# A change to a kernel

A Trainium2 kernel in raw Bass. Each change is traced through the code before it is run; then its result is given, and at the end why.

## The inputs

From the reference program:

~~~python
kernel_name = 'mk_vit_tower_d1_tok_img768_r4_e8acd8'
~~~

The reference program's inputs, by name, type and shape:

~~~text
x: float32 [64, 3, 224, 224]
L0_tok_freq_weight_h: float32 [16]
L0_tok_freq_weight_w: float32 [9]
L0_tok_proj_w: float32 [192, 432]
L0_tok_proj_b: float32 [192]
L0_tok_cls_token: float32 [1, 1, 192]
L0_tok_position_embeddings: float32 [1, 197, 192]
L0_attn_A_re: float32 [192, 64]
L0_attn_A_im: float32 [192, 64]
L0_attn_B_mat: float32 [192, 64]
L0_attn_C_mat: float32 [192, 64]
L0_attn_delta: float32 [192]
L0_ffn_router_w: float32 [192, 8]
L0_ffn_w_gate: float32 [8, 192, 192]
L0_ffn_w_up: float32 [8, 192, 192]
L0_ffn_w_down: float32 [8, 192, 192]
L0_ffn_ws_gate: float32 [192, 768]
L0_ffn_ws_up: float32 [192, 768]
L0_ffn_ws_down: float32 [768, 192]
L0_ffn_sg_w: float32 [192, 1]
L0_ffn_sg_b: float32 [1]
~~~

## The kernel

This version passes the check below. Parts that the changes do not touch are left out, as marked.

~~~python
from contextlib import ExitStack
import numpy as np
import concourse.bass as bass
from concourse import mybir
F32 = mybir.dt.float32
F16 = mybir.dt.float16
U32 = mybir.dt.uint32
ALU = mybir.AluOpType
ACT = mybir.ActivationFunctionType
B, C, IMG, P = 64, 3, 224, 16
SIDE = IMG // P
NPATCH = SIDE * SIDE
HALF = NPATCH // 2
SEQ = NPATCH + 1
D = 192
# ... lines 16 to 19 left out
NST = 64
E, HE, HS = 8, 192, 768
# ... lines 22 to 39 left out
RW = SKIP + 1 + HALF + TC
# ... lines 41 to 43 left out
BT, NT = 512, 4
LAST_NT = 3
NBLK = NTOK // BT + 1
CLASS_TILE = LAST_NT - 1
NSH = HS // 128
# ... lines 49 to 51 left out
W_EXPERT = 4 * HE + 2 * D
W_COLS = W_SHARED + E * W_EXPERT
UNIT = BT
# ... lines 55 to 62 left out
NU = 60
NLATE = 5
NOW = NBLK - NLATE
PACE = [5, 5, 4] * ((NBLK - 1) // 3) + [8]
XR = 8
# ... lines 68 to 74 stand in the diff
        for s in range(P):
            q = ((-r) % P, (-s) % P)
            if q == (r, s):
                selfs.append((r, s))
            elif (r, s) < q:
                pairs.append(((r, s), q))
    first = [p for p, _ in pairs] + selfs[:2]
    second = [q for _, q in pairs] + selfs[:2]
# ... lines 83 to 137 left out
def clear_corners(nc, tile, done):
    for first, last, width in ((32, 64, TC - 32), (64, HALF, TC - 64)):
        nc.vector.memset(tile[first:last, :, :, width:TC], 0.0).then_inc(done, 1)
def load_toeplitz(queue, pairs, tile, n, landed):
    at, step = n * CG * RW, (2 * RW, CG // 2)
    for first, last, width in BANDS:
        queue.dma_start(tile[first:last, :, :, 0:width].rearrange("p q c t w -> p (q c) (t w)"),
                        bass.AP(pairs.tensor, at + 2 * (SKIP + 1 + first),
                                [(2, last - first), step, (1, 2 * width)])).then_inc(landed, 16)
    queue.dma_start(tile[HALF:HALF + 1].rearrange("p q c t w -> p (q c) (t w)"),
                    bass.AP(pairs.tensor, at + 2 * SKIP, [(RW * D, 1), step, (1, 2 * TC)])).then_inc(landed, 16)
def embed(nc, io, outer, u, area, taps, pairs, resid, cls, consts, early_in, corners, row_out, yc, uc, k0, spare, weights):
    with ExitStack() as ctx:
        def sb(name, shape, dt=F32):
            return ctx.enter_context(nc.sbuf_tensor(name, shape, dt))
        def sem(name):
            return outer.enter_context(nc.semaphore(name))
# ... lines 155 to 207 left out
        s = {name: sem(name) for name in names}
        x_in = [sem(f"x_in{i}") for i in range(NSLOT)]
        e_in = [sem(f"e_in{i}") for i in range(2)]
# ... lines 211 to 384 left out
        def tensor(pe):
# ... lines 386 to 395 left out
            def tap_products(g, m):
                half, n = divmod((g - KG) * GI + m, NCG // 2)
                part = slice(half * NST, (half + 1) * NST)
# ... lines 399 to 441 left out
            def step(ins):
                n[0] += 1
                ins.then_inc(s["vector_done"], 1)
                dve.wait_ge(s["vector_done"], n[0])
# ... lines 446 to 627 left out
        return {"sync": sync, "tensor": tensor, "scalar": scalar, "gpsimd": gpsimd, "vector": vector, "sems": s,
                "class_rows": class_rows, "class_products": class_products, "rows_stored": rows_stored}
def mix(nc, outer, embedded, u, area, pairs, early_in, corners, row_out, spare, io, weights):
    with ExitStack() as ctx:
        def sb(name, shape, dt=F32):
            return ctx.enter_context(nc.sbuf_tensor(name, shape, dt))
        def sem(name):
            return outer.enter_context(nc.semaphore(name))
# ... lines 636 to 642 left out
        t_in = [sem(f"t_in{i}") for i in range(NTAP)]
        conv0, conv1, y0, y1 = (sem(n) for n in ("conv0", "conv1", "y0", "y1"))
        u_ready, out_done = embedded["sems"]["u_ready"], embedded["sems"]["out_done"]
        def channel(n, q, c):
            return n // HG * DH + q * DQ + n % HG * CQ + c
        def sync(sp):
            def load(n):
                if n < HG:
                    load_toeplitz(sp, pairs, early[n % NEARLY], n, early_in[n % NEARLY])
                else:
                    load_toeplitz(sp, pairs, t[n % NTAP], n, t_in[n % NTAP])
# ... lines 654 to 666 left out
        def tensor(pe):
            pe.wait_ge(u_ready, NG + 1)
            pe.wait_ge(out_done, 16 * 2)
            for n in range(NCG):
# ... lines 671 to 683 left out
                for bank, done in enumerate((conv0, conv1)):
# ... lines 685 to 695 left out
                    last.then_inc(done, 1)
# ... lines 697 to 727 left out
        def done(queue):
# ... lines 729 to 740 left out
def load_weights(queue, io, weights, n):
    at, width = weight_pieces()[n]
    queue.dma_start(weights["stage"][n % 2][:, 0:width], io["w_all"][:, at:at + width]).then_inc(weights["in"][n % 2], 16)
def load_constants(nc, io, ctx):
    def sb(name, shape, dt=F32):
        return ctx.enter_context(nc.sbuf_tensor(name, shape, dt))
    k = {"w_r": sb("wrf", [128, 2, E + 1]),
# ... lines 748 to 753 left out
         "in": ctx.enter_context(nc.semaphore("const_in"))}
    return k
def feed_forward(nc, io, embedded, mixing, sums, row_out, weights, resid, cls, routed, parts, out, consts):
    with ExitStack() as ctx:
        t = {"w": [ctx.enter_context(nc.sbuf_tensor(f"ffn_w_{n}", [128, W_COLS], F16)) for n in ("hi", "lo")],
             "ident": consts["ident"],
             "units": ctx.enter_context(nc.sbuf_tensor("units", [128, 2, NU], U32)),
             "expert": ctx.enter_context(nc.sbuf_tensor("expert", [128, NU], F32)),
             "pairs": ctx.enter_context(nc.sbuf_tensor("pairs", [128, 1], U32)),
             "xt": [ctx.enter_context(nc.sbuf_tensor(f"xt{i}", [128, 3, BT], F16)) for i in range(XR)],
# ... lines 764 to 770 stand in the diff
        block = ctx.enter_context(nc.Block())
# ... lines 772 to 832 left out
def shared_expert(nc, io, outer, sems, t, mixing, row_out, weights, resid, cls, routed, out, consts):
    with ExitStack() as ctx:
        def sb(name, shape, dt=F32):
            return ctx.enter_context(nc.sbuf_tensor(name, shape, dt))
        def sem(name):
            return outer.enter_context(nc.semaphore(name))
# ... lines 839 to 843 left out
        ones = sb("ones", [128, 128], F16)
# ... lines 845 to 853 left out
        stage = weights["stage"]
# ... lines 855 to 890 left out
        over = stage[0][:, table_at:table_at + E * NBLK].rearrange("p (e b) -> p e b", e=E)
        units = sb("units_of", [128, E])
        table_at += E * NBLK
        starts = stage[0][:, table_at:table_at + (E + 1) * E].rearrange("p (a e) -> p a e", e=E)
        start = sb("start", [128, E + 1])
        jump = sb("jump", [128, E + 1])
        ge, gj = (stage[1][:, i * NU * (E + 1):(i + 1) * NU * (E + 1)].rearrange("p (u e) -> p u e", u=NU)
# ... lines 898 to 904 stand in the diff
        hf = [sb(f"hf{i}", [128, BT]) for i in range(2)]
# ... lines 906 to 911 left out
        px16 = [psx[:, i].bitcast(F16) for i in range(2)]
# ... lines 913 to 923 stand in the diff
        def schedule(body):
            at = 0
            for p, n in enumerate(PACE):
                body(p, at, n)
                at += n
            assert at == NSH * NOW
        def turn(p):
            return 2 if p and PACE[p - 1] == 4 else 1
        def sync(sp):
            def load(b, q):
                n = patch_tiles(b)
                for half in range(2):
                    at = 1 + half * HALF + b * NT
                    sp.dma_start(hin[q][half * B:(half + 1) * B, 0:n],
                                 resid.rearrange("(b l) d -> b l d", l=SEQ)[:, at:at + n]).then_inc(s[f"rows_in{q}"], 16)
# ... lines 939 to 947 left out
            sp.dma_start(t["class"][:], cls[0:1].to_broadcast([128, D])).then_inc(s["class_in"], 16)
            stage_in(2)
            stage_in(3)
            for b in range(NBLK - 2):
                sp.wait_ge(s["h2_ready"], b + 1)
                load(b + 2, b % 2)
                if b + 2 == NBLK - 1:
                    sp.dma_start(hin[b % 2][:, CLASS_TILE], cls[1:2].to_broadcast([128, D])).then_inc(s["class_in"], 16)
# ... lines 956 to 961 left out
            sp.wait_ge(s["units_ready"], 1)
# ... lines 963 to 972 left out
            for q in range(NR):
                sp.wait_ge(s[f"sent{q}"], 32 * sum(tiles(b) for b in range(q, NBLK, NR)))
        def tensor(pe):
            def transposes(b, nt):
                pe.wait_ge(s["xlo_ready"], b + 1)
                for c in range(3):
                    if c == 2 and b:
                        pe.wait_ge(s["ranks_read"], b)
# ... lines 981 to 983 left out
                    if c:
                        last.then_inc(s["xt_ps"], 1)
            def router(b, nt):
                pe.wait_ge(s["xt_0"], b + 1)
                pe.wait_ge(s["xt_a"], b + 1)
# ... lines 989 to 994 left out
                last.then_inc(s["lg_ps"], 1)
# ... lines 996 to 1004 left out
            def up(c):
                b, m = divmod(c, NSH)
                if c >= 2:
                    pe.wait_ge(s["hf_ready"], c - 1)
                for k, (ps, done) in enumerate(((psg, "g_ps"), (psu, "u_ps"))):
# ... lines 1010 to 1014 left out
                    last.then_inc(s[done], 1)
            def down(c):
                b, m = divmod(c, NSH)
                pe.wait_ge(s["hl_ready"], c + 1)
                for t in range(NT):
                    if m == 0 and t % 2 == 0 and b:
                        pe.wait_ge(s["out_ready"], 2 * (b - 1) + t // 2 + 1)
# ... lines 1022 to 1028 left out
                last.then_inc(s["down"], 1)
# ... lines 1030 to 1035 left out
            def body(p, at, n):
                for i in range(n):
                    c = at + i
                    up(c)
                    if i == turn(p):
                        ranks(p)
                    if c == 2:
                        pe.wait_ge(s["stage_lo"], 4)
                    if c >= 2:
                        down(c - 2)
                    if i == 2 and p + 1 < NBLK:
                        transposes(p + 1, tiles(p + 1))
                    if i == 3 and p + 1 < NBLK:
                        router(p + 1, tiles(p + 1))
# ... lines 1050 to 1052 left out
        def scalar(act):
# ... lines 1054 to 1104 left out
            def body(p, at, n):
                r = p + 1
                for i in range(n):
                    c = at + i
                    silu(c)
                    if c:
                        high(c - 1)
                    if i == 0 and r < NBLK:
                        normal(r, tiles(r))
                        x_high(r, tiles(r))
                    if i == 1:
                        tanh(p, tiles(p))
                    if i == 2 and r < NBLK:
                        x_out(r, tiles(r))
                    if i == 3 and staged_at(p):
                        stage_high(staged_at(p))
            schedule(body)
            high(NSH * NOW - 1)
        def gpsimd(pool):
# ... lines 1124 to 1144 left out
            def send(b, t):
                q = b % NR
                if t == 0:
                    pool.wait_ge(s["slots_ready"], b + 1)
                    if b == NBLK - 1:
                        pool.wait_ge(s["near"], 16 * E)
                    if b:
                        pool.wait_ge(s["carried"], b)
                    nc.gpsimd.tensor_tensor(carry[:], eps[:, 0], eps[:, 0], ALU.add).then_inc(s["carried"], 1)
                for k in range(2):
                    nc.gpsimd.indirect_dma_start(
                        out=routed[:, :], out_offset=bass.IndirectOffsetOnAxis(ap=slot[q][:, k, t:t + 1], axis=0),
                        in_=rows_w[q][:, t, :], in_offset=None, bounds_check=XROWS - 1,
                        oob_is_err=False).then_inc(s[f"sent{q}"], 16)
# ... lines 1159 to 1162 left out
            def body(p, at, n):
                a = p + 2
                if p == FILLED:
                    pool.wait_ge(s["stage_lo"], len(pieces))
                    nc.gpsimd.memset(fill.bitcast(F32), 0.0).then_inc(s["fill_ready"], 1)
                send(p, 0)
                send(p, 1)
                if a < NBLK:
                    rstd(a, tiles(a))
                send(p, 2)
                if a < NBLK:
                    x_low(a, tiles(a))
                if tiles(p) == NT:
                    send(p, 3)
            schedule(body)
        def vector(dve):
# ... lines 1179 to 1181 left out
            nc.vector.tensor_tensor(wr[1][:], wrf[:], wr[0][:], ALU.subtract).then_inc(s["wr_ready"], 1)
# ... lines 1183 to 1204 left out
            def step(ins, b, k):
                ins.then_inc(s["route"], 1)
                dve.wait_ge(s["route"], ROUTE * b + k)
            def logits(b, q, nt):
                dve.wait_ge(s["lg_ps"], b + 1)
# ... lines 1210 to 1216 left out
                nc.vector.tensor_tensor(z[:, 0:nt, 0:1], m8[:, 0:nt, 0:1], m8[:, 0:nt, 1:2],
                                        ALU.subtract).then_inc(s["route"], 1)
# ... lines 1219 to 1234 left out
            def read_ranks(b, nt):
# ... lines 1236 to 1239 left out
                nc.vector.tensor_tensor(base[:], base[:], psx[:, 1, 384 + NT * E:384 + (NT + 1) * E],
                                        ALU.add).then_inc(s["ranks_read"], 1)
                if b == NBLK - 2:
                    dve.wait_ge(s["ranks_read"], b + 1)
                    nc.vector.tensor_copy(base_u[:], base[:]).then_inc(s["units_ready"], 1)
            def slots(b, nt):
                q = b % NR
                dve.wait_ge(s["th_ready"], b + 1)
# ... lines 1248 to 1250 left out
                last.then_inc(s["route"], 1)
# ... lines 1252 to 1261 left out
                dve.wait_ge(s["route"], ROUTE * b + 9)
# ... lines 1263 to 1270 left out
                if b >= NR:
                    dve.wait_ge(s[f"sent{q}"], SENT * (b // NR))
                nc.vector.tensor_copy(slot[q][:, :, 0:nt], slotf[:, :, 0:nt]).then_inc(s["slots_ready"], 1)
            def unit_table():
                k = [1]
                def step(ins):
                    k[0] += 1
                    ins.then_inc(s["table"], 1)
                    dve.wait_ge(s["table"], k[0])
# ... lines 1280 to 1291 left out
                step(nc.vector.tensor_tensor(ge[:], const("unit").unsqueeze(2).to_broadcast(shape),
                                             start[:].unsqueeze(1).to_broadcast(shape), ALU.is_ge))
                step(nc.vector.tensor_tensor(gj[:], ge[:], jump[:].unsqueeze(1).to_broadcast(shape), ALU.mult))
                nc.vector.tensor_reduce(t["expert"][:], ge[:], op=ALU.add, axis=X)
                step(nc.vector.tensor_reduce(rowf[:], gj[:], op=ALU.add, axis=X))
                step(nc.vector.tensor_scalar(t["expert"][:], t["expert"][:], 1.0, None, ALU.subtract))
                nc.vector.scalar_tensor_tensor(out=rowf[:], in0=const("unit"), scalar=float(UNIT), in1=rowf[:],
                                               op0=ALU.mult, op1=ALU.add)
                step(nc.vector.tensor_scalar(colf[:], t["expert"][:], float(E - 1), None, ALU.min))
# ... lines 1301 to 1310 stand in the diff
                dve.wait_ge(s["sg_ready"], c + 1)
                dve.wait_ge(s["u_ps"], c + 1)
                if c >= 2:
                    dve.wait_ge(s["hl_ready"], c - 1)
                nc.vector.scalar_tensor_tensor(out=hf[i][:], in0=psu[:, i], scalar=1.0 / SCALE, in1=sg[i][:],
                                               op0=ALU.mult, op1=ALU.mult).then_inc(s["hf_ready"], 1)
            def low(c):
                dve.wait_ge(s["hh_ready"], c + 1)
                nc.vector.tensor_tensor(hl[c % 2][:], hf[c % 2][:], hh[c % 2][:],
                                        ALU.subtract).then_inc(s["hl_ready"], 1)
            def token_out(b):
                dve.wait_ge(s["down"], NSH * (b + 1))
                for i in range(NT):
# ... lines 1324 to 1327 left out
                    if i % 2:
                        last.then_inc(s["out_ready"], 1)
            nc.vector.tensor_copy(base[:], const("cap")).then_inc(s["table"], 1)
            dve.wait_ge(s["table"], 1)
            def stage_low(n):
# ... lines 1333 to 1335 left out
                nc.vector.scalar_tensor_tensor(out=lo, in0=stage[n % 2][:, 0:width], scalar=SCALE, in1=hi,
                                               op0=ALU.mult, op1=ALU.subtract).then_inc(s["stage_lo"], 1)
# ... lines 1338 to 1344 left out
            def body(p, at, n):
                r = p + 1
                for i in range(n):
                    c = at + i
                    hidden(c)
                    if i == turn(p):
                        read_ranks(p, tiles(p))
                    if c:
                        low(c - 1)
                    if c % NSH == 1 and c > NSH:
                        token_out(c // NSH - 1)
                    if i == 0 and p and staged_at(p - 1):
                        stage_low(staged_at(p - 1))
                    if i == 0 and p and PACE[p - 1] == 4:
                        logits(p, p % 2, tiles(p))
                    if i == turn(p):
                        slots(p, tiles(p))
                    if i == n - 2 and r + 1 < NBLK:
                        add(r + 1, (r + 1) % 2, tiles(r + 1))
                    if i == 4 and r < NBLK:
                        logits(r, r % 2, tiles(r))
                    if i == 3 and p == FILLED + 1:
                        dve.wait_ge(s["fill_ready"], 1)
                        nc.vector.tensor_copy(fill[:, :, XW // 2:XW // 2 + 1],
                                              ids[:, NBLK * NT:(NBLK + 1) * NT].unsqueeze(2)
                                              ).then_inc(s["fill_ready"], 1)
                    if i == 3 and r == NBLK:
                        unit_table()
# ... lines 1373 to 1376 left out
def routed_experts(nc, outer, sems, t, weights, routed, parts):
    with ExitStack() as ctx:
        def sb(name, shape, dt=F32):
            return ctx.enter_context(nc.sbuf_tensor("unit_" + name, shape, dt))
# ... lines 1381 to 1384 left out
        gates = [sb(f"gates{i}", [128, NT]) for i in range(RY)]
        span = sb("span", [128, NT])
# ... lines 1387 to 1398 stand in the diff
        y = [sb(f"yu{i}", [128, NT, D]) for i in range(RY)]
# ... lines 1400 to 1402 left out
        ctx.enter_context(nc.psum_tensor("u_unused", [128, 3, 512], F32))
        pso = ctx.enter_context(nc.psum_tensor("u_out", [128, 2, 512], F32))
        names = ("x_in0", "x_in1", "x_in2", "x_in3", "w_in0", "w_in1", "w_in2", "w_in3", "parts_ready", "meta", "g_ps", "u_ps", "c_ps", "sg0_ready",
# ... lines 1406 to 1427 stand in the diff
        def wait(eng, name, value):
            if not (isinstance(value, int) and value <= 0):
# ... lines 1430 to 1437 stand in the diff
                sp.dma_start(words[:, bass.ds(i * NT, NT)],
                             routed[bass.ds(at, UNIT), XW // 2:RX // 2].rearrange("(t p) d -> p t d", p=128)
                             ).then_inc(s[f"w_in{k}"], 16)
            schedule(n, sp, load)
            return n
        def tensor(pe):
            n = pairs(nc.tensor, pe)
            pe.wait_ge(sems["ranks_read"], NBLK)
            def up(i, k, landed):
                col = table(nc.tensor, 1, i)
                pe.wait_ge(s[f"x_in{k}"], landed)
                x = xt[k]
                wait(pe, "h0_ready", i)
                wait(pe, "h1_ready", i)
                pe.wait_ge(sems["ranks_read"], NBLK)
                for k, (ps, done) in enumerate(((psg, "g_ps"), (psu, "u_ps"), (psc, "c_ps"))):
# ... lines 1454 to 1458 left out
                    last.then_inc(s[done], 1)
            def down(i, q):
                col = table(nc.tensor, 1, i)
                wait(pe, "y_d", i)
                wait(pe, "y_a", i)
                pe.wait_ge(s["h0l_ready"], i + 1)
                pe.wait_ge(s["h1l_ready"], i + 1)
                pe.wait_ge(sems["ranks_read"], NBLK)
                prods = ((h0h, 0, 4 * HE), (h0h, 1, 4 * HE), (h0l, 0, 4 * HE), (h1s, 0, 4 * HE + D),
                         (h1s, 1, 4 * HE + D))
                for k in range(NT):
                    o = pso[:, k // 2, (k % 2) * D:(k % 2 + 1) * D]
                    for m, (h, part, off) in enumerate(prods):
                        last = nc.tensor.matmul(o, h[q][:, k * 128:(k + 1) * 128],
# ... lines 1473 to 1479 stand in the diff
                if not (isinstance(i, int) and i == 0):
                    down(i - 1, 1 - q)
            schedule(n, pe, body)
            down(last_unit(n)[0], 1)
            return n
# ... lines 1485 to 1499 stand in the diff
                act.wait_ge(s["c_ps"], i + 1)
                wait(act, "h1_ready", i)
                nc.scalar.activation(sg1[S], psc[0:H1], ACT.Silu, scale=1.0 / SCALE).then_inc(s["sg1_ready"], 1)
                act.wait_ge(s["h0_ready"], i + 1)
                wait(act, "down", i - 1)
                nc.scalar.copy(h0h[q][:], h0[q][:]).then_inc(s["h0h_ready"], 1)
# ... lines 1506 to 1526 stand in the diff
                        out=parts[:, :], out_offset=bass.IndirectOffsetOnAxis(ap=token[r][:, k:k + 1], axis=0),
                        in_=y[r][:, k, :], in_offset=None, bounds_check=2 * NTOK - 1,
                        oob_is_err=False).then_inc(s[f"sent{r}"], 16)
# ... lines 1530 to 1545 stand in the diff
                nc.vector.scalar_tensor_tensor(out=shift[:].unsqueeze(2), in0=first, scalar=expert,
                                               in1=span[:].unsqueeze(2), op0=ALU.is_equal,
                                               op1=ALU.mult).then_inc(s["parts_ready"], 1)
                nc.vector.scalar_tensor_tensor(out=gate1[:].unsqueeze(2), in0=first, scalar=expert,
                                               in1=word[:, :, 2:3].bitcast(F32), op0=ALU.is_equal,
                                               op1=ALU.mult).then_inc(s["parts_ready"], 1)
                dve.wait_ge(s["parts_ready"], 2 * i + 2)
                wait(dve, f"sent{r}", emptied)
                wait(dve, "y_a", i - 1)
# ... lines 1555 to 1562 stand in the diff
                for k in range(2):
                    last = nc.vector.tensor_scalar(y[r][:, k], pso[:, 0, k * D:(k + 1) * D], gates[r][:, k:k + 1], None,
# ... lines 1565 to 1571 stand in the diff
                nc.vector.scalar_tensor_tensor(out=h0[q][:], in0=psu[:], scalar=1.0 / SCALE, in1=sg0[:], op0=ALU.mult,
                                               op1=ALU.mult).then_inc(s["h0_ready"], 1)
                dve.wait_ge(s["sg1_ready"], i + 1)
                nc.vector.scalar_tensor_tensor(out=h1[q][S], in0=psc[S], scalar=1.0 / SCALE, in1=sg1[S],
                                               op0=ALU.mult, op1=ALU.mult).then_inc(s["h1_ready"], 1)
                dve.wait_ge(s["h0h_ready"], i + 1)
                nc.vector.tensor_tensor(h0l[q][:], h0[q][:], h0h[q][:], ALU.subtract).then_inc(s["h0l_ready"], 1)
# ... lines 1579 to 1590 stand in the diff
        def sb(name, shape, dt=F32):
            return ctx.enter_context(nc.sbuf_tensor("end_" + name, shape, dt))
        def sem(name):
            return outer.enter_context(nc.semaphore("e_" + name))
        RING, BEHIND = 5, 3
        wa, wb, wd = shared_weights(t)
        xt, alpha = t["xt"], t["alpha"]
        y = [sb(f"part{i}", [128, 2, NT, D]) for i in range(RING - 1)]
        sb("gap", [128, 40])
        sg = [weights["stage"][0][:, i * BT:(i + 1) * BT] for i in range(2)]
        hf = [weights["stage"][1][:, i * BT:(i + 1) * BT] for i in range(2)]
        hh = [sb(f"hh{i}", [128, BT], F16) for i in range(2)]
        hl = [sb(f"hl{i}", [128, BT], F16) for i in range(2)]
        y.append(sb(f"part{RING - 1}", [128, 2, NT, D]))
        psg = ctx.enter_context(nc.psum_tensor("end_gate", [128, 2, 512], F32))
        psu = ctx.enter_context(nc.psum_tensor("end_up", [128, 2, 512], F32))
        ctx.enter_context(nc.psum_tensor("end_unused", [128, 2, 512], F32))
        pso = ctx.enter_context(nc.psum_tensor("end_out", [128, 2, 512], F32))
        y_in = [sem(f"y_in{i}") for i in range(RING)]
# ... lines 1610 to 1616 stand in the diff
            j, m = divmod(c, NSH)
            return NOW + j, m, tiles(NOW + j)
# ... lines 1619 to 1628 stand in the diff
                for k in range(2):
                    at = k * NTOK + b * BT
                    sp.dma_start(y[i][:, k, 0:n], parts[at:at + n * 128].rearrange("(p t) d -> p t d", t=n)
                                 ).then_inc(y_in[i], 16)
                    if b == LAST:
                        at = k * NTOK + CLASS_ROW
                        sp.dma_start(y[i][0:B, k, CLASS_TILE], parts[at:at + B]).then_inc(y_in[i], 16)
# ... lines 1636 to 1643 left out
            for b in range(NBLK):
                if b >= BEHIND:
                    store(b - BEHIND)
                if b >= RING:
                    sp.wait_ge(stored[(b - RING) % BEHIND], 32 * ((b - RING) // BEHIND + 1))
                load(b)
# ... lines 1650 to 1652 left out
                sp.wait_ge(stored[i], 32 * len(range(i, NBLK, BEHIND)) + (16 if i == LAST % BEHIND else 0))
        def tensor(pe, rounds):
# ... lines 1655 to 1661 stand in the diff
                    for a, (wt, x) in enumerate(prods):
                        last = nc.tensor.matmul(ps[:, c % 2, 0:nt * 128], wt[:, k, cols],
                                                xt[b % XR][:, x, 0:nt * 128], start=(a == 0), stop=(a == 4))
# ... lines 1665 to 1677 stand in the diff
                        last = nc.tensor.matmul(o, hx[c % 2][:, k * 128:(k + 1) * 128], wd[i][:, m],
                                                start=(a == 0 and m == 0 and k % 2 == 0),
                                                stop=(a == 2 and m == NSH - 1), skip_group_check=True)
                last.then_inc(down_ps, 1)
            for c in range(CHUNKS + 2):
                if c < CHUNKS:
                    up(c)
                if c >= 2:
                    down(c - 2)
        def scalar(act):
# ... lines 1688 to 1703 stand in the diff
                i, n = b % RING, patch_tiles(b)
                pool.wait_ge(y_in[i], 32 * (b // RING + 1) + (32 if b == LAST else 0))
# ... lines 1706 to 1708 left out
                                        ALU.add).then_inc(pair_added, 1)
# ... lines 1710 to 1728 stand in the diff
                        out=sums, in0=halves(pso[:, i // 2, (i % 2) * D:(i % 2 + 1) * D]),
                        scalar=alpha[b % XR][:, i:i + 1], in1=sums, op0=ALU.mult, op1=ALU.add)
                    if i % 2 or i == tiles(b) - 1:
                        last.then_inc(out_ready, 1)
            def combine(b):
# ... lines 1734 to 1740 stand in the diff
                total = tile_halves(y[i][:, 0, 0:n])
                nc.vector.tensor_tensor(total, block_sums(t, b), total, ALU.add).then_inc(all_added, 1)
            done = 0
# ... lines 1744 to 1757 left out
def build(nc, io, out):
    taps = nc.dram_tensor("taps", (D, RW), F32, kind="Internal").ap()
    pairs = nc.dram_tensor("tap_pairs", (D // 2, RW, 2), F32, kind="Internal").ap()
# ... lines 1761 to 1764 left out
    with ExitStack() as outer:
# ... lines 1766 to 1768 left out
        weights = {"stage": [outer.enter_context(nc.sbuf_tensor(f"stage{i}", [128, W_EXPERT], F32)) for i in range(2)],
                   "in": [outer.enter_context(nc.semaphore(f"stage_in{i}")) for i in range(2)]}
# ... lines 1771 to 1782 left out
def constants():
# ... lines 1784 to 1789 left out
    iota = np.broadcast_to(np.arange(E, dtype=np.float32), (128, NT, E))
    row = np.arange(128)[:, None]
    slot = row * NT + np.arange(NT)[None]
    last = np.concatenate([row * CLASS_TILE + np.arange(CLASS_TILE)[None], CLASS_TILE * 128 + row, 0 * row], 1)
    ids = [b * BT + slot for b in range(NBLK - 1)] + [(NBLK - 1) * BT + last, NOWHERE + 0 * slot]
    return {"fa": fa, "fx": fx, "signs": signs, "iota": np.ascontiguousarray(iota),
            "ids": np.concatenate(ids, 1).astype(np.uint32), "ctab": table_constants(),
# ... lines 1797 to 1803 stand in the diff
        at += width
    return fields, at
def table_constants():
    fields, total = table_fields()
    t = np.zeros((128, total), np.float32)
    valid = np.ones((128, 2, NT), np.float32)
    valid[B:, 1, CLASS_TILE] = 0.0
    far = (1.0 - valid) * XROWS
# ... lines 1812 to 1818 stand in the diff
def layout(inputs):
    g = {k.replace("L0_", ""): np.asarray(v) for k, v in inputs.items()}
    first, second, _, rest = pixel_fold()
    x = g["x"].reshape(B, C, SIDE, P, SIDE, P).transpose(1, 3, 5, 0, 2, 4).reshape(C, P * P, NG, GT)
# ... lines 1823 to 1872 left out
~~~

## The check

Each version is built for the chip and then run in the instruction-level simulator with its race detector on. The run must end, and the outputs must be finite and agree with the reference within bounds. A version can fail by a data race, a semaphore race, a deadlock, NaN or inf, wrong values, a read of memory that it has not written, or a refusal by the build. The simulator fills memory that was never written with NaN and refuses most reads of bytes that still belong to an earlier tile.

## Change 1, to the kernel above

~~~diff
--- before.py
+++ after.py
@@ -68,7 +68,7 @@
 MAX_UNITS = 2 * NTOK // UNIT + E
 MIN_UNITS = -(-2 * NTOK // UNIT)
 STRAIGHT = MIN_UNITS - 2
-RY = 3
+RY, RL = 6, 4
 def pixel_fold():
     pairs, selfs = [], []
     for r in range(P):
@@ -764,7 +764,8 @@
              "alpha": [ctx.enter_context(nc.sbuf_tensor(f"alpha{i}", [128, NT], F32)) for i in range(XR)],
              "sums": sums, "class": ctx.enter_context(nc.sbuf_tensor("class_sums", [128, D], F32))}
         sems = {name: ctx.enter_context(nc.semaphore(name)) for name in
-                ("units_ready", "ranks_read", "out_ready", "sent0", "sent1", "sent2", "r_sent0", "r_sent1", "r_sent2", "r_y_a", "r_y_d", "r_turn")}
+                ("g_ps", "u_ps", "sg_ready", "hf_ready", "hh_ready", "hl_ready", "down",
+                 "units_ready", "ranks_read", "out_ready", "sent0", "sent1", "sent2", *(f"r_sent{i}" for i in range(RY)), "r_y_a", "r_y_d", "r_turn")}
         shared = shared_expert(nc, io, ctx, sems, t, mixing, row_out, weights, resid, cls, routed, out, consts)
         experts = routed_experts(nc, ctx, sems, t, weights, routed, parts)
         end = finish(nc, ctx, sems, t, weights, parts, out)
@@ -898,7 +899,7 @@
                   for i in range(2))
         rowf = sb("rowf", [128, NU])
         colf = sb("colf", [128, NU])
-        pairs2 = sb("pairs2", [128, NU // 2])
+        pairs2 = sb("pairs2", [128, NU // RL])
         pairf = sb("pairf", [128, 1])
         sg = [sb(f"sg{i}", [128, BT]) for i in range(2)]
         hin = [sb(f"hin{i}", [128, NT, D]) for i in range(2)]
@@ -913,11 +914,10 @@
         names = ("class_in", "oh_ready", "rank_ps", "slots_ready", "last_block",
                  "carried", "table", "fill_ready", "fillers", "near", "stage_hi", "stage_lo", "wrf_hi", "wr_ready", "memsets",
                  "rows_in0", "rows_in1", "h2_ready", "stats_ready", "mv_ready", "nm_ready", "ve_ready", "rs_ready", "nb_ready", "xn_ready",
-                 "xhi_ready", "xlo_ready", "xt_ps", "xt_0", "xt_a", "lg_ps", "route", "th_ready",
-                 "g_ps", "u_ps", "sg_ready", "hf_ready",
-                 "hh_ready", "hl_ready", "down")
+                 "xhi_ready", "xlo_ready", "xt_ps", "xt_0", "xt_a", "lg_ps", "route", "th_ready")
         s = {name: sem("b_" + name) for name in names}
-        s.update((name, sems[name]) for name in ("units_ready", "ranks_read", "out_ready", "sent0", "sent1", "sent2"))
+        s.update((name, sems[name]) for name in ("g_ps", "u_ps", "sg_ready", "hf_ready", "hh_ready", "hl_ready", "down",
+                                                 "units_ready", "ranks_read", "out_ready", "sent0", "sent1", "sent2"))
         ROUTE = 10
         FILLED = NBLK - 5
         SENT = 32 * NT
@@ -1301,10 +1301,10 @@
                 step(nc.vector.tensor_scalar(colf[:], colf[:], float(W_EXPERT), float(W_SHARED), ALU.mult, ALU.add))
                 nc.vector.tensor_copy(t["units"][:, 0], rowf[:]).then_inc(s["units_ready"], 1)
                 nc.vector.tensor_copy(t["units"][:, 1], colf[:]).then_inc(s["units_ready"], 1)
-                step(nc.vector.tensor_tensor(pairs2[:], start[:, E:E + 1].to_broadcast([128, NU // 2]),
+                step(nc.vector.tensor_tensor(pairs2[:], start[:, E:E + 1].to_broadcast([128, NU // RL]),
                                              const("even"), ALU.is_gt))
                 step(nc.vector.tensor_reduce(pairf[:], pairs2[:], op=ALU.add, axis=X))
-                step(nc.vector.tensor_scalar(pairf[:], pairf[:], float(STRAIGHT // 2), None, ALU.subtract))
+                step(nc.vector.tensor_scalar(pairf[:], pairf[:], float(STRAIGHT // RL), None, ALU.subtract))
                 nc.vector.tensor_copy(t["pairs"][:], pairf[:]).then_inc(s["units_ready"], 1)
             def hidden(c):
                 i = c % 2
@@ -1387,12 +1387,12 @@
         shift = sb("shift", [128, NT])
         gate1 = sb("gate_part", [128, NT])
         token = [sb(f"token{i}", [128, NT], U32) for i in range(RY)]
-        XB = 4
+        XB = RL
         xt = [sb(f"xtu{i}", [128, 3, UNIT], F16) for i in range(XB)]
         words = sb("words", [128, NU * NT, 4], U32)
         sg0, sg1 = (weights["stage"][0][:, i * UNIT:(i + 1) * UNIT] for i in range(2))
         h0 = [sb(f"h0_{i}", [128, UNIT]) for i in range(2)]
-        h1 = [sb(f"h1_{i}", [128, UNIT]) for i in range(2)]
+        h1 = [weights["stage"][1][:, i * UNIT:(i + 1) * UNIT] for i in range(2)]
         h0h = [sb(f"h0h{i}", [128, UNIT], F16) for i in range(2)]
         h0l = [sb(f"h0l{i}", [128, UNIT], F16) for i in range(2)]
         h1s = [sb(f"h1s{i}", [128, UNIT], F16) for i in range(2)]
@@ -1406,22 +1406,22 @@
                  "sg1_ready", "h0_ready", "h1_ready", "h0h_ready", "h0l_ready", "h1h_ready", "h1l_ready", "down",
                  "const_ready")
         s = {name: outer.enter_context(nc.semaphore("r_" + name)) for name in names}
-        s.update((name, sems["r_" + name]) for name in ("sent0", "sent1", "sent2", "y_a", "y_d", "turn"))
-        def place(i, q):
-            return (i + 2) % RY if isinstance(i, int) else q
+        s.update((name, sems["r_" + name]) for name in (*(f"sent{i}" for i in range(RY)), "y_a", "y_d", "turn"))
+        def place(i):
+            return (i - STRAIGHT + RL) % RY
         def pairs(eng, queue):
             queue.wait_ge(sems["units_ready"], 4)
-            return eng.value_load(t["pairs"][0:1, 0:1], min_val=(MIN_UNITS - STRAIGHT) // 2,
-                                  max_val=(MAX_UNITS + 1 - STRAIGHT) // 2)
+            return eng.value_load(t["pairs"][0:1, 0:1], min_val=-(-(MIN_UNITS - STRAIGHT) // RL),
+                                  max_val=-(-(MAX_UNITS - STRAIGHT) // RL))
         def schedule(n, eng, body):
             for i in range(STRAIGHT):
-                body(i, i % 2, i % XB, 16 * (i // XB + 1), 64 * ((i - 1) // RY))
+                body(i, i % 2, i % XB, 16 * (i // XB + 1), place(i - 1), 64 * ((i - 1) // RY))
             with eng.Fori(0, n) as j:
-                for i in range(2):
-                    body(2 * j + (STRAIGHT + i), i, i, 16 * j + 16 * (STRAIGHT // XB + 1),
-                         64 * j + 64 * ((STRAIGHT - 1) // RY + i))
+                for i in range(RL):
+                    body(RL * j + (STRAIGHT + i), i % 2, i, 16 * j + 16 * (STRAIGHT // XB + 1), (i - 1) % RL,
+                         64 * j + 64 * ((STRAIGHT - 1) // RY + (i > 0)))
         def last_unit(n):
-            return 2 * n + (STRAIGHT - 1), 64 * n + 64 * ((STRAIGHT - 1) // RY)
+            return RL * n + (STRAIGHT - 1), RL - 1, 64 * n + 64 * ((STRAIGHT - 1) // RY)
         def table(eng, row, i):
             lo, hi = ((0, XROWS - UNIT), (W_SHARED, W_SHARED + (E - 1) * W_EXPERT))[row]
             return eng.value_load(t["units"][0:1, row, bass.ds(i, 1)], min_val=lo, max_val=hi)
@@ -1430,8 +1430,8 @@
                 eng.wait_ge(s[name], value)
         def sync(sp):
             n = pairs(nc.sync, sp)
-            def load(i, q, k, landed, emptied):
-                wait(sp, "h1_ready", i - (XB if isinstance(i, int) else 2) + 1)
+            def load(i, q, k, landed, r, emptied):
+                wait(sp, "h1_ready", i - XB + 1)
                 at = table(nc.sync, 0, i)
                 sp.dma_start_transpose(xt[k][:], routed[bass.ds(at, UNIT), 0:XW // 2].bitcast(F16)
                                        ).then_inc(s[f"x_in{k}"], 16)
@@ -1473,7 +1473,7 @@
                                                 w[part][:, bass.ds(col + off, D)],
                                                 start=(m == 0 and k % 2 == 0), stop=(m == 4), skip_group_check=True)
                 last.then_inc(s["down"], 1)
-            def body(i, q, k, landed, emptied):
+            def body(i, q, k, landed, r, emptied):
                 up(i, k, landed)
                 if isinstance(i, int) and i == 0:
                     pe.wait_ge(sems["out_ready"], 2 * NOW)
@@ -1485,15 +1485,14 @@
         def scalar(act):
             n = pairs(nc.scalar, act)
             S = slice(128 - H1, 128)
-            def y_out(i, q, emptied):
-                r = place(i, q)
+            def y_out(i, r, emptied):
                 act.wait_ge(s["down"], i + 1)
                 wait(act, f"sent{r}", emptied)
                 act.wait_ge(s["meta"], i + 1)
                 for k in range(2, NT):
                     last = nc.scalar.mul(y[r][:, k], pso[:, 1, (k - 2) * D:(k - 1) * D], gates[r][:, k:k + 1])
                 last.then_inc(s["y_a"], 1)
-            def body(i, q, k, landed, emptied):
+            def body(i, q, k, landed, r, emptied):
                 act.wait_ge(s["g_ps"], i + 1)
                 wait(act, "h0_ready", i)
                 nc.scalar.activation(sg0[:], psg[:], ACT.Silu, scale=1.0 / SCALE).then_inc(s["sg0_ready"], 1)
@@ -1506,21 +1505,20 @@
                 act.wait_ge(s["h1_ready"], i + 1)
                 nc.scalar.copy(h1s[q][S], h1[q][S]).then_inc(s["h1h_ready"], 1)
                 if not (isinstance(i, int) and i == 0):
-                    y_out(i - 1, 1 - q, emptied)
+                    y_out(i - 1, r, emptied)
             schedule(n, act, body)
-            unit, emptied = last_unit(n)
-            y_out(unit, 1, emptied)
+            unit, r, emptied = last_unit(n)
+            y_out(unit, r, emptied)
         def gpsimd(pool):
             n = pairs(nc.gpsimd, pool)
-            def send(i, q, turn):
-                r = place(i, q)
+            def send(i, r, turn):
                 pool.wait_ge(s["meta"], i + 1)
                 pool.wait_ge(s["y_a"], i + 1)
                 pool.wait_ge(s["y_d"], i + 1)
                 if not isinstance(i, int):
                     pool.wait_ge(s["turn"], turn)
                 if not isinstance(i, int) or i == STRAIGHT - 2:
-                    done = 32 if not isinstance(i, int) else 64 * (STRAIGHT // RY) - 32
+                    done = 64 // RL if not isinstance(i, int) else 64 * (STRAIGHT // RY) - 64 // RL
                     nc.gpsimd.tensor_tensor(carry[:], const[:], const[:], ALU.add).then_inc(s["turn"], done)
                 for k in range(NT):
                     nc.gpsimd.indirect_dma_start(
@@ -1530,16 +1528,16 @@
             nc.gpsimd.memset(const[:], 0.0).then_inc(s["const_ready"], 1)
             nc.gpsimd.memset(span[:], float(NTOK)).then_inc(s["const_ready"], 1)
             pool.wait_ge(s["const_ready"], 2)
-            def body(i, q, k, landed, emptied):
+            def body(i, q, k, landed, r, emptied):
                 if not (isinstance(i, int) and i == 0):
-                    send(i - 1, 1 - q, emptied + 32 * (1 - q))
+                    send(i - 1, r, emptied + 64 * (k == 0) + 64 // RL * (k - 1))
             schedule(n, pool, body)
-            send(last_unit(n)[0], 1, last_unit(n)[1] + 32)
+            unit, r, emptied = last_unit(n)
+            send(unit, r, emptied + 64 - 64 // RL)
         def vector(dve):
             n = pairs(nc.vector, dve)
             S = slice(128 - H1, 128)
-            def meta(i, q, emptied):
-                r = place(i, q)
+            def meta(i, r, emptied):
                 word = words[:, bass.ds(i * NT, NT)]
                 first = word[:, :, 1:2].bitcast(F32)
                 expert = t["expert"][:, bass.ds(i, 1)]
@@ -1555,8 +1553,7 @@
                 nc.vector.tensor_tensor(token[r][:].unsqueeze(2), shift[:].unsqueeze(2), word[:, :, 0:1], ALU.add)
                 nc.vector.tensor_tensor(gates[r][:].unsqueeze(2), gate1[:].unsqueeze(2), word[:, :, 3:4].bitcast(F32),
                                         ALU.add).then_inc(s["meta"], 1)
-            def y_out(i, q, emptied):
-                r = place(i, q)
+            def y_out(i, r, emptied):
                 dve.wait_ge(s["down"], i + 1)
                 wait(dve, f"sent{r}", emptied)
                 dve.wait_ge(s["meta"], i + 1)
@@ -1565,7 +1562,7 @@
                                                    ALU.mult)
                 last.then_inc(s["y_d"], 1)
             dve.wait_ge(s["const_ready"], 2)
-            def body(i, q, k, landed, emptied):
+            def body(i, q, k, landed, r, emptied):
                 dve.wait_ge(s[f"w_in{k}"], landed)
                 dve.wait_ge(s["sg0_ready"], i + 1)
                 dve.wait_ge(s["u_ps"], i + 1)
@@ -1579,12 +1576,12 @@
                 dve.wait_ge(s["h1h_ready"], i + 1)
                 nc.vector.tensor_tensor(h1s[q][0:H1], h1[q][S], h1s[q][S], ALU.subtract).then_inc(s["h1l_ready"], 1)
                 if not (isinstance(i, int) and i == 0):
-                    meta(i - 1, 1 - q, emptied)
-                    y_out(i - 1, 1 - q, emptied)
+                    meta(i - 1, r, emptied)
+                    y_out(i - 1, r, emptied)
             schedule(n, dve, body)
-            unit, emptied = last_unit(n)
-            meta(unit, 1, emptied)
-            y_out(unit, 1, emptied)
+            unit, r, emptied = last_unit(n)
+            meta(unit, r, emptied)
+            y_out(unit, r, emptied)
         return {"sync": sync, "tensor": tensor, "scalar": scalar, "gpsimd": gpsimd, "vector": vector}
 def finish(nc, outer, sems, t, weights, parts, out):
     with ExitStack() as ctx:
@@ -1610,7 +1607,8 @@
         stored = [sem(f"stored{i}") for i in range(BEHIND)]
         pair_added, all_added = sem("pair_added"), sem("all_added")
         g_ps, u_ps, sg_ready, hf_ready, hh_ready, hl_ready, down_ps, out_ready = (
-            sem(n) for n in ("g_ps", "u_ps", "sg_ready", "hf_ready", "hh_ready", "hl_ready", "down_ps", "out_ready"))
+            sems[n] for n in ("g_ps", "u_ps", "sg_ready", "hf_ready", "hh_ready", "hl_ready", "down", "out_ready"))
+        DONE = NSH * NOW
         CHUNKS = NSH * NLATE
         FIRST_COMBINED = 6
         def place(c):
@@ -1619,10 +1617,11 @@
         LAST = NBLK - 1
         CLASS_ROW = LAST * BT + CLASS_TILE * 128
         def sync(sp, rounds):
-            for q in range(2):
+            for q in range(RL):
                 sp.wait_ge(sems[f"r_sent{q}"], 64 * rounds + 64 * (STRAIGHT // RY))
             sp.wait_ge(sems["r_turn"], 64 * rounds + 64 * (STRAIGHT // RY))
-            sp.wait_ge(sems["r_sent2"], 64 * (STRAIGHT // RY))
+            for q in range(RL, RY):
+                sp.wait_ge(sems[f"r_sent{q}"], 64 * (STRAIGHT // RY))
             images = out[0:NTOK].rearrange("(b l) d -> b l d", l=SEQ)
             def load(b):
                 i, n = b % RING, patch_tiles(b)
@@ -1655,7 +1654,7 @@
             def up(c):
                 b, m, nt = place(c)
                 if c >= 2:
-                    pe.wait_ge(hf_ready, c - 1)
+                    pe.wait_ge(hf_ready, DONE + c - 1)
                 for k, (ps, done) in enumerate(((psg, g_ps), (psu, u_ps))):
                     cols = slice(m * 128, (m + 1) * 128)
                     prods = ((wa[0], 0), (wa[1], 0), (wa[0], 2), (wb[0], 1), (wb[1], 1))
@@ -1665,13 +1664,13 @@
                     last.then_inc(done, 1)
             def down(c):
                 b, m, nt = place(c)
-                pe.wait_ge(hl_ready, c + 1)
+                pe.wait_ge(hl_ready, DONE + c + 1)
                 if c == 0:
-                    pe.wait_ge(sems["r_y_d"], 2 * rounds + STRAIGHT)
-                    pe.wait_ge(sems["r_y_a"], 2 * rounds + STRAIGHT)
+                    pe.wait_ge(sems["r_y_d"], RL * rounds + STRAIGHT)
+                    pe.wait_ge(sems["r_y_a"], RL * rounds + STRAIGHT)
                 for k in range(nt):
                     if m == 0 and k % 2 == 0 and c:
-                        pe.wait_ge(out_ready, 2 * (b - NOW - 1) + k // 2 + 1)
+                        pe.wait_ge(out_ready, 2 * (b - 1) + k // 2 + 1)
                     o = pso[:, k // 2, (k % 2) * D:(k % 2 + 1) * D]
                     prods = ((hh, 0), (hh, 1), (hl, 0))
                     for a, (hx, i) in enumerate(prods):
@@ -1688,16 +1687,16 @@
             for c in range(CHUNKS + 1):
                 if c < CHUNKS:
                     n = place(c)[2] * 128
-                    act.wait_ge(g_ps, c + 1)
+                    act.wait_ge(g_ps, DONE + c + 1)
                     if c >= 2:
-                        act.wait_ge(hf_ready, c - 1)
+                        act.wait_ge(hf_ready, DONE + c - 1)
                     nc.scalar.activation(sg[c % 2][:, 0:n], psg[:, c % 2, 0:n], ACT.Silu,
                                          scale=1.0 / SCALE).then_inc(sg_ready, 1)
                 if c >= 1:
                     n = place(c - 1)[2] * 128
-                    act.wait_ge(hf_ready, c)
+                    act.wait_ge(hf_ready, DONE + c)
                     if c >= 3:
-                        act.wait_ge(down_ps, c - 2)
+                        act.wait_ge(down_ps, DONE + c - 2)
                     nc.scalar.copy(hh[(c - 1) % 2][:, 0:n], hf[(c - 1) % 2][:, 0:n]).then_inc(hh_ready, 1)
         def gpsimd(pool):
             for b in range(NBLK):
@@ -1710,19 +1709,19 @@
         def vector(dve):
             def hidden(c):
                 i, n = c % 2, place(c)[2] * 128
-                dve.wait_ge(sg_ready, c + 1)
-                dve.wait_ge(u_ps, c + 1)
+                dve.wait_ge(sg_ready, DONE + c + 1)
+                dve.wait_ge(u_ps, DONE + c + 1)
                 if c >= 2:
-                    dve.wait_ge(hl_ready, c - 1)
+                    dve.wait_ge(hl_ready, DONE + c - 1)
                 nc.vector.scalar_tensor_tensor(out=hf[i][:, 0:n], in0=psu[:, i, 0:n], scalar=1.0 / SCALE,
                                                in1=sg[i][:, 0:n], op0=ALU.mult, op1=ALU.mult).then_inc(hf_ready, 1)
             def low(c):
                 i, n = c % 2, place(c)[2] * 128
-                dve.wait_ge(hh_ready, c + 1)
+                dve.wait_ge(hh_ready, DONE + c + 1)
                 nc.vector.tensor_tensor(hl[i][:, 0:n], hf[i][:, 0:n], hh[i][:, 0:n],
                                         ALU.subtract).then_inc(hl_ready, 1)
             def token_out(b):
-                dve.wait_ge(down_ps, NSH * (b - NOW + 1))
+                dve.wait_ge(down_ps, NSH * (b + 1))
                 for i in range(tiles(b)):
                     sums = tile_sums(t, b, i)
                     last = nc.vector.scalar_tensor_tensor(
@@ -1734,7 +1733,7 @@
                 i = b % RING
                 dve.wait_ge(pair_added, b + 1)
                 if b >= NOW:
-                    dve.wait_ge(out_ready, 2 * (b - NOW + 1))
+                    dve.wait_ge(out_ready, 2 * (b + 1))
                 n = patch_tiles(b)
                 if b == LAST:
                     nc.vector.tensor_tensor(y[i][0:B, 0, n], t["class"][0:B], y[i][0:B, 0, n], ALU.add)
@@ -1797,7 +1796,7 @@
             "ident": np.eye(128, dtype=np.float16), "tri": np.triu(np.ones((128, 128)), 1).astype(np.float16)}
 def table_fields():
     widths = (("valid", 2 * NT), ("far", 2 * NT), ("cap", E), ("starts", E + 1), ("thr", NBLK), ("unit", NU),
-              ("below", (E + 1) * E), ("even", NU // 2))
+              ("below", (E + 1) * E), ("even", NU // RL))
     fields, at = {}, 0
     for name, width in widths:
         fields[name] = (at, width)
@@ -1812,7 +1811,7 @@
     valid[:, 1, LAST_NT:] = 0.0
     values = {"valid": valid.reshape(128, -1), "far": far.reshape(128, -1), "cap": np.arange(E) * CAP,
               "starts": np.r_[0, np.full(E, CAP)], "thr": np.arange(NBLK) * UNIT, "unit": np.arange(NU),
-              "below": np.tril(np.ones((E + 1, E)), -1).reshape(-1), "even": 2 * np.arange(NU // 2)}
+              "below": np.tril(np.ones((E + 1, E)), -1).reshape(-1), "even": RL * np.arange(NU // RL)}
     for name, (at, width) in fields.items():
         t[:, at:at + width] = values[name]
     return t
~~~

### Trace

1. Hunks in order.
- `RY, RL = 6, 4`: output ring of six slots, loop body of four units.
- Seven FFN semaphores move into the shared `sems`, with `r_sent0..5`.
- `pairs2`, `const("even")` and `pairf` count in fours.
- `gates`, `token` and `y` grow from 3 to 6. `h1` leaves its own space for `weights["stage"][1]`.
- `place`, `pairs`, `schedule`, `last_unit` are rewritten, and all bodies take `r`.
- `sync.load` waits on `h1_ready`, `i - XB + 1`.
- Pool `turn` counts change.
- `finish`: waits on six `r_sent`, and offsets `DONE` and `2 * (b + 1)`.
- `table_fields` narrows "even".

2. Constants. NTOK = 64*197 = 12608, NBLK = 25, NOW = 20, NSH = 6. MIN_UNITS = 50, MAX_UNITS = 49 + 8 = 57, STRAIGHT = 48. PACE sums to 120 = 6*20. `pairs2` has 15 entries comparing the total with 0, 4, ..., 56, so the count is ceil(total/4), minus 12: total 50 gives 1, total 57 gives 3. `value_load` bounds are 1 and 3. The last unit is 59, inside NU = 60.

3. Slots. `place(u) = (u - 44) % 6`, equal to (u + 4) % 6.
- Straight u = 0: slot 4, emptied 0. u = 6: slot 4, emptied 64, one earlier use.
- Loop j = 0, i = 0: u = 47, r = 3, emptied 64*(47//6) = 448. Slot 3 was used by u = 5, 11, ..., 41, seven times. They agree.
- i = 1: u = 48, r = 0, emptied 512. Slot 0 was used by 2, ..., 44, eight times.
- j = 1, i = 0: u = 51, r = 3, emptied 512; the eighth use was u = 47.
- `last_unit(n)` is 4n + 47, r = 3, emptied 64n + 448.
- `finish` expects 64n + 512 on slots 0..3 and 512 on 4 and 5.

Every count is the exact number of earlier sends.

4. `turn`. At u = 46 the increment is 64*8 - 16 = 496. u = 47 waits emptied + 64 - 16 = 496, adds 16. u = 48 (k = 1) waits 512 + 0; u = 50 (k = 3) waits 544. j = 1, k = 0 waits 512 + 64 - 16 = 560, and 496 + 4*16 = 560. The last send waits 64n + 496. Final value 64n + 512, as `finish` asks. Closed.

5. `xt` ring. Slot i % 4 is loaded for unit i after `h1_ready` reaches i - 3, which is unit i - 4 finished. Landed in the loop is 16j + 208 = 16*13 at i = 48. Closed.

6. Shared semaphores in `finish`. The seven shared counters reach 120 in the shared expert and `out_ready` reaches 40. `DONE + c + 1` continues from 120. `out_ready` in `down`: b = 21, k = 0 waits 41, the first bank of block 20. `combine(20)` waits 42. The `c < 2` cases skip reuse waits as before, and the experts' rounds separate the two users. Closed.

7. `h1` in stage[1], width 1152 columns, 1024 used. Earlier there: `ge`, `gj`, read by the Vector engine before `units_ready` 4. Later there: `hf` of `finish`. The last unit's `h1` reads are the ScalarE copy (seen through `h1h_ready`) and the Vector subtract; Vector's last `y_out` waits `down`, which needs `h1l_ready`. So `hf` cannot overtake. Dtype and partitions of `h1[q][S]` are unchanged.

8. Idle units. `rowf` is unit*512 plus jumps and is not clamped. Up to three idle units (total 53 runs 56) now exist where one did, so rows would reach two units further past the experts' end. XROWS, CAP, `jump` and the filler DMAs are left out, so whether those rows exist and are written cannot be settled here.

9. SBUF layout. `routed_experts` and `finish` each open their own ExitStack; the first is closed before the second, so their tensors start at one base. Bytes per partition, with s the space in front of `xt` (gates, span, shift, gate_part, token and lines 1381 to 1384):
- before: `xt` 4*3072 = 12288, `words` 3840, `h0` 4096, `h1` 4096, `h0h`, `h0l`, `h1s` 6144, so `y` starts at s + 30464;
- after: `h1` is gone and s grows by 3 gates and 3 tokens, 192 bytes as placed, so `y` starts at s + 26560 (s the old value). y[0] covers s + 26560 to s + 29632.
- `finish`: four parts of 6144 = 24576, `gap` 160, `hh` 24736 to 26784, `hl[0]` to 27808, `hl[1]` to 28832, then the fifth part.

Before, `hl` ended below `y` whatever s was. Now, with s a few hundred bytes, y[0] lies over both `hl` tiles. Only more than about 2.3 KiB in lines 1381 to 1384 would avoid this; the printed members of s take under 300 bytes before the change.

10. Is y[0] free when `hl` is written? The last use of slot 0 is u = 48 + 4(n - 1). Pool issues four `indirect_dma_start` reading `y[r][:, k, :]` with `.then_inc(s[f"sent{r}"], 16)`. Afterwards Vector handles the three remaining units with r = 1, 2, 3, waiting on `sent1`, `sent2`, `sent3` for earlier uses only. The next wait on `sent0` would belong to another round. `turn` is incremented by a Pool `tensor_tensor` that waits for no send.

In `finish`, `low(0)` waits only `hh_ready`, DONE + 1, which comes from ScalarE after `hf_ready`, after PE `up(0)` and `g_ps`. None of the printed waits in that chain names `r_sent`. Only `sync` and `tensor` receive `rounds`; the tensor part waits `r_y_d` and `r_y_a`, which precede the send. `sync` does wait `r_sent0`, but that reaches Vector only through `pair_added`, at the first combine; FIRST_COMBINED = 6 suggests after several chunks, though the loop in lines 1744 to 1757 is left out.

11. The Trainium skill's DMA page says a transfer is known complete only when its semaphore has its full increment. So the DMA read of y[0] and Vector's write of `hl[0]` have no order: a write against an outstanding read. The part loads themselves come after all six `r_sent` waits and are safe.

12. Remaining places. `y` writes start after `down(0)`, which waits `out_ready` 40, so the larger ring does not touch live shared buffers. `xt` and `words` shift by 192 bytes against shared buffers; the neighbours are left out. Net SBUF growth is about 5 KiB, and the total cannot be formed.

13. Weighing. Counts and slots agree throughout. The strongest fault is `hl` of `finish` over y[0], whose last send nobody on Vector has awaited; the order is missing on every run. It depends on the small size of lines 1381 to 1384. The idle rows of step 8 are a second, unsettled risk. Forecast: the race detector reports a data race on SBUF.

Verdict before the run: it fails with a data race (chance of passing: 30 in 100).

### Result

The version failed with a data race.

~~~text
RaceCondition: Single-core race (core 0)
WRITE(end_hl0) without proper synchronization with prior op READ(unit_yu0) that updates r_sent0 to 528, but this WRITE only waited on r_sent0 >= 512. The prior op is SDMA packets on SWDGE queue 0 (qPoolDynamic) engines 0,1,2,3,4,5,6,7,8,9,10,11,12,13,14,15 (#390 on engine 0).
Prior Instruction I-18867 :  PL DMACopy out=[dt.float32@parts_set:[[192, 25216], [1, 192]]] in=[dt.float32@unit_yu0_set:[[768, 128], [1, 192]], dt.uint32@unit_token0_set:[[4, 128], [1, 1]], R[Pool_val_25215_18865]] queue=qPoolDynamic mode=Copy oob_is_err=False cce_op=AluOpType.bypass single_packet=False ant_dge_precooked=False  update:S[r_sent0]+=16
Current Instruction I-23652 : DVE TensorTensor wait:S[hh_ready]>=121 out=[dt.float16@end_hl0_set:[[512, 128], [1, 512]]] in=[dt.float32@stage1_set:[[1152, 128], [1, 512]], dt.float16@end_hh0_set:[[512, 128], [1, 512]]] op=AluOpType.subtract  update:S[hl_ready]++1
~~~

## Trying a fix

Steps 9 to 11 found it: `end_hl0` lies over `unit_yu0`, whose last sends raise `r_sent0` from 512 past 528, while `low(0)` waits only `hh_ready` 121. A repair can order slot 0's final sends before ScalarE and Vector; `tensor`, holding `rounds`, heads both chains.

~~~diff
--- before.py
+++ after.py
@@ -1656,4 +1656,6 @@
                 if c >= 2:
                     pe.wait_ge(hf_ready, DONE + c - 1)
+                if c == 0:
+                    pe.wait_ge(sems["r_sent0"], 64 * rounds + 64 * (STRAIGHT // RY))
                 for k, (ps, done) in enumerate(((psg, g_ps), (psu, u_ps))):
                     cols = slice(m * 128, (m + 1) * 128)
~~~

The wait asks for slot 0's full total, 576 with one round, the count `sync` already uses. `g_ps` and `u_ps` then carry the order to `hh`, `hf` and `hl`; `hl` ends at 28832, below slot 1. Pool's final sends need nothing from `finish`, so no deadlock arises, and no space changes. The remaining risk is a later fault in the parts of `finish` not yet reached, likely small. Chance of passing: 85 in 100.

The patched version passed the check.

The pass confirms that a wait on slot 0's last sends closes the race, and shows no second fault (not run on a chip). The patch cures it: `g_ps` and `u_ps` carry the order to ScalarE and Vector. It gives up the overlap of `up(0)` with those sends, which `up(0)` itself does not need. The order of the tensors in `finish` is another place to mend.

## Why change 1 failed

The rule is the DMA page's in the Trainium skill: only the full semaphore increment shows that a DMA is done. Before the change no wait was needed, since `hl` ended below where `y` began, whatever the space before `xt`.

A chip has the same missing order: a late DMA read would send `hl` bytes into `parts` (not run).

The trace in hindsight. The forecast was right. Steps 9 to 11 decided it.

Step 9, "more than about 2.3 KiB in lines 1381 to 1384 would avoid this", is wrong: the space, counted as before the change, must total 2272 bytes and its printed tiles took 288, so 1984 in those lines would do. The step also rested on those left-out lines; the message settles it, since an overlap with `hl[0]` needs a total below 1248.

Step 10 guessed at the combine loop from `FIRST_COMBINED`; the message confirms that Vector had seen only the count from before the send. Step 8's idle rows remain in the patched version, whose pass clears them only for the unit total simulated.

To carry over. When a tile leaves a scope or a ring grows, add up the addresses of that scope and of the scopes that share its space again, and for each tile that now lies over an earlier DMA's source or destination check that the engine writing it has itself, or through its waits, seen that DMA's full increment.
